# A change to a kernel

A Trainium2 kernel in Tile. Each change is traced through the code before it is run; then its result is given, and at the end why.

## The inputs

The reference program's inputs, by name, type and shape:

~~~text
L0_attn_x: float32 [2, 1024, 256]
L0_attn_Wq: float32 [256, 256]
L0_attn_Wk: float32 [256, 256]
L0_attn_Wv: float32 [256, 256]
L0_attn_Wp: float32 [256, 256]
L0_attn_bp: float32 [256]
L0_ffn_W_fc: float32 [1024, 256]
L0_ffn_W_proj: float32 [256, 1024]
L1_attn_wq_a: float32 [192, 256]
L1_attn_q_a_ln_w: float32 [192]
L1_attn_wq_b: float32 [3072, 192]
L1_attn_wkv_a: float32 [128, 256]
L1_attn_kv_a_ln_w: float32 [64]
L1_attn_wkv_b: float32 [4096, 64]
L1_attn_wo: float32 [256, 2048]
L1_ffn_w1: float32 [704, 256]
L1_ffn_w2: float32 [704, 256]
L1_ffn_w3: float32 [256, 704]
~~~

## The kernel

This version passes the check below. Parts that the changes do not touch are left out, as marked.

~~~python
from contextlib import ExitStack
import concourse.bass as bass
import concourse.tile as tile
from concourse import mybir
from concourse._compat import with_exitstack
from concourse.masks import make_identity
F32 = mybir.dt.float32
BF16 = mybir.dt.bfloat16
AF = mybir.ActivationFunctionType
ALU = mybir.AluOpType
AX = mybir.AxisListType
P = 128
B, S, E = 2, 1024, 256
NT = B * S // P
TB = S // P
KC = E // P
SC = 512
H0, D0 = 16, 16
HID0 = 1024
NH, NOPE, ROPE, VH = 16, 128, 64, 128
LQ, LKV = 192, 64
# ... lines 22 to 29 left out
def two_layers(ctx: ExitStack, tc: tile.TileContext, a: dict, out: bass.AP):
# ... lines 31 to 33 left out
    const = ctx.enter_context(tc.tile_pool(name="const", bufs=1))
    small = ctx.enter_context(tc.tile_pool(name="small", bufs=8))
    main = ctx.enter_context(tc.tile_pool(name="main", bufs=1))
    x_sb = main.tile([P, NT, E], F32, tag="x", name="x_sb")
    for g in range(4):
        nc.sync.dma_start(x_sb[:, 4 * g : 4 * g + 4, :], x_d[:, 4 * g : 4 * g + 4, :])
    ident = const.tile([P, P], F32, tag="ident", name="ident")
    make_identity(nc, ident)
    maskz = const.tile([P, SC], BF16, tag="maskz", name="maskz")
    nc.gpsimd.memset(maskz, 0.0)
    nc.gpsimd.affine_select(
        out=maskz[:, SC - P :], in_=maskz[:, SC - P :], compare_op=ALU.is_ge, fill=MASKED, base=0,
        pattern=[[-1, P]], channel_multiplier=1,
    )
    zeros = const.tile([P, 1], BF16, tag="zeros", name="zeros")
    nc.gpsimd.memset(zeros, 0.0)
    ones = const.tile([P, P], F32, tag="ones", name="ones")
    nc.gpsimd.memset(ones, 1.0)
    eps = {}
    for key, v in (("ln", 1e-5), ("rms0", 1.1920929e-07), ("rms1", 1e-6)):
        eps[key] = const.tile([P, 1], F32, tag=f"eps_{key}", name=f"eps_{key}")
        nc.gpsimd.memset(eps[key], v)
    turn = [0]
    def copy_out(dst, src, scale=None):
        turn[0] += 1
        if turn[0] % 2:
            if scale is None:
                nc.vector.tensor_copy(dst, src)
            else:
                nc.vector.tensor_scalar(dst, src, scale, None, ALU.mult)
        else:
            nc.scalar.activation(dst, src, AF.Copy, scale=1.0 if scale is None else scale)
    def layernorm_T(scratch, xnT, ps_bank):
        mv = scratch.tile([P, NT, 2], F32, tag="ln_mv", name="ln_mv")
        rstd = scratch.tile([P, NT], F32, tag="ln_rstd", name="ln_rstd")
        for g in range(4):
            for n in range(4 * g, 4 * g + 4):
                st = small.tile([P, 6], F32, tag="ln_st", name="ln_st")
                nc.vector.bn_stats(st, x_sb[:, n, :])
                nc.vector.bn_aggr(mv[:, n, :], st)
            r = rstd[:, 4 * g : 4 * g + 4]
            nc.scalar.activation(r, mv[:, 4 * g : 4 * g + 4, 1], AF.Sqrt, bias=eps["ln"])
            nc.vector.reciprocal(r, r)
            for n in range(4 * g, 4 * g + 4, 2):
                pt = ps_bank("t")
                for k in range(2):
                    xn = scratch.tile([P, E], F32, tag="xn", name="xn")
                    nc.vector.tensor_scalar(
                        xn, x_sb[:, n + k, :], mv[:, n + k, 0:1], rstd[:, n + k : n + k + 1],
                        ALU.subtract, ALU.mult,
                    )
                    for kc in range(KC):
                        nc.tensor.transpose(
                            pt[:, (2 * kc + k) * P : (2 * kc + k + 1) * P],
                            xn[:, kc * P : (kc + 1) * P], ident,
                        )
                copy_out(
# ... lines 91 to 121 stand in the diff
        stage = []
        for i in range(3):
            t = l0.tile([P, H0, GC], F32, tag=f"stage{i}", name=f"stage{i}")
            nc.gpsimd.memset(t, 0.0 if i == 0 else 1.0)
            stage.append(t)
        nmx = []
        for k in range(2):
            t = l0.tile([P, TB, P], F32, tag=f"nmx{k}", name=f"nmx{k}")
# ... lines 130 to 203 stand in the diff
                    pt[:, j * P : (j + 1) * P], vT[:, (4 * half + j) * P : (4 * half + j + 1) * P], ident
                )
            nc.scalar.copy(
                values[g][:, 4 * half : 4 * half + 4, :].rearrange("p j d -> p (j d)"), pt
            )
        def quad(t, c, rows=32):
            return t[32 * c : 32 * c + rows]
        MAXIMA = [(3, 0), (2, 0), (1, 0), (0, 0)] + [(i, 0) for i in range(4, 8)] + [
            (i, SC) for i in (7, 6, 5, 4)
        ]
        WEIGHTS = [(0, j) for j in range(4)] + [(1, j) for j in range(8)]
        WIDTH = [512, 384, 256, 128] + [512] * 4 + [512, 384, 256, 128]
# ... lines 216 to 222 stand in the diff
                nc.tensor.matmul(
                    t[:, :w], quad(q, c, D0)[:, i * P : (i + 1) * P], quad(k, c, D0)[:, k0 : k0 + w],
                    start=True, stop=True, tile_position=(32 * c, 0),
                )
                tiles.append(t)
            def reduce():
# ... lines 229 to 235 stand in the diff
                        )
                    else:
# ... lines 238 to 256 stand in the diff
                nc.tensor.matmul(
                    t[:, c % 2, :w], quad(k, c, D0 + 1)[:, j * P : (j + 1) * P],
                    quad(q, c, D0 + 1)[:, at : at + w],
                    start=True, stop=True, tile_position=(32 * c, 0),
                )
            def weights():
                nc.scalar.activation(p[:, pair[0] : pair[0] + 2, :w], t[:, :, :w], AF.Exp)
                if j >= 4 * iq:
                    nc.gpsimd.affine_select(
                        out=p[:, pair[0] : pair[0] + 2, :P], in_=p[:, pair[0] : pair[0] + 2, :P],
                        compare_op=ALU.is_ge, fill=0.0, base=0,
                        pattern=[[0, 2], [1, P]], channel_multiplier=-1,
                    )
            return weights
        def product(g, n, part):
# ... lines 272 to 282 stand in the diff
                    quad(box["o"], c)[:, SC - w + lo : SC - w + hi],
                    values[g][:, j, 32 * c : 32 * c + 32], p[:, c, lo:hi],
# ... lines 285 to 296 stand in the diff
                nc.tensor.transpose(pt[:, i * P : (i + 1) * P], o[:, i * P : (i + 1) * P], ident)
# ... lines 298 to 304 stand in the diff
            )
        def project_out(b, i):
# ... lines 307 to 313 stand in the diff
            def rest():
                po = ps_bank()
                for m in range(2):
                    nc.tensor.matmul(
                        po[:, :E], ctxT[:, m, :], wp[:, m, :], start=(m == 0), stop=(m == 1)
                    )
# ... lines 320 to 418 stand in the diff
        l1t = phase.enter_context(tc.tile_pool(name="l1t", bufs=2))
        big = phase.enter_context(tc.tile_pool(name="big", bufs=3))
        dram = scope.enter_context(tc.tile_pool(name="dram1", bufs=1, space=bass.MemoryType.DRAM))
        ps = phase.enter_context(tc.tile_pool(name="ps", bufs=2, space=bass.MemoryType.PSUM))
        def big_tile(shape, name):
            return big.tile(shape, F32, tag="big", name=name)
        def ps_wide():
            return ps.tile([P, 2 * SC], F32, tag="wide", name="ps_wide")
        def ps_bank(tag):
            return ps.tile([P, SC], F32, tag=tag, name=f"ps_{tag}")
        wa = l1t.tile([P, KC, LQ + LKV + ROPE], F32, tag="wa", name="wa", bufs=1)
        nc.sync.dma_start(wa, a["wa"])
        w1 = l1t.tile([P, KC, HID1P], F32, tag="w1", name="w1", bufs=1)
        nc.scalar.dma_start(w1, a["w1"])
        w2 = l1t.tile([P, KC, HID1P], F32, tag="w2", name="w2", bufs=1)
        nc.gpsimd.dma_start(w2, a["w2"])
        w3 = l1t.tile([P, HC1, E], F32, tag="w3", name="w3", bufs=1)
        nc.scalar.dma_start(w3, a["w3"])
        cosk = l1t.tile([P, TB, 32], F32, tag="cosk", name="cosk", bufs=1)
        nc.sync.dma_start(cosk, a["cosk"])
        sink = l1t.tile([P, TB, 32], F32, tag="sink", name="sink", bufs=1)
        nc.sync.dma_start(sink, a["sink"])
        lnq = l1t.tile([RC, 2], F32, tag="lnq", name="lnq", bufs=1)
        nc.sync.dma_start(lnq, a["lnq"])
        lnkv = l1t.tile([P, LKV], F32, tag="lnkv", name="lnkv", bufs=1)
        nc.sync.dma_start(lnkv, a["lnkv"])
        wpe = l1.tile([RC, 2, NPAIR, P], F32, tag="wpe", name="wpe")
        nc.gpsimd.dma_start(wpe, a["wpe"])
        xnT = main.tile([P, KC, B * S], F32, tag="xnT", name="xnT1")
        layernorm_T(l1t, xnT, ps_bank)
        qa = l1t.tile([P, NT, LQ], F32, tag="qa", name="qa", bufs=1)
        ckv = l1t.tile([P, NT, LKV + ROPE], F32, tag="ckv", name="ckv", bufs=1)
        ssq = l1t.tile([P, NT], F32, tag="ssq", name="ssq", bufs=1)
        ssk = l1t.tile([P, NT], F32, tag="ssk", name="ssk", bufs=1)
        for n in range(NT):
            pa = ps_bank("o")
            for kc in range(KC):
                nc.tensor.matmul(
                    pa[:, : LQ + LKV + ROPE], xnT[:, kc, n * P : (n + 1) * P], wa[:, kc, :],
                    start=(kc == 0), stop=(kc == KC - 1),
                )
            nc.vector.tensor_copy(qa[:, n, :], pa[:, :LQ])
            nc.vector.tensor_copy(ckv[:, n, :], pa[:, LQ : LQ + LKV + ROPE])
            jq = l1t.tile([P, LQ], F32, tag="sg", name="jq")
            nc.scalar.activation(jq, pa[:, :LQ], AF.Square, accum_out=ssq[:, n : n + 1])
            jk = l1t.tile([P, LKV], F32, tag="sg", name="jk")
            nc.scalar.activation(jk, pa[:, LQ : LQ + LKV], AF.Square, accum_out=ssk[:, n : n + 1])
        for ss, width in ((ssq, LQ), (ssk, LKV)):
            nc.scalar.activation(ss, ss, AF.Sqrt, bias=eps["rms1"], scale=1.0 / width)
            nc.vector.reciprocal(ss, ss)
        nc.vector.tensor_scalar(ssq, ssq, QK_SCALE, None, ALU.mult)
        def ternary1(w, key):
            n = w.shape[1]
            tot = small.tile([P, 1], F32, tag="tot", name="tot")
            nc.vector.tensor_reduce(tot, w, AX.X, ALU.add, apply_absolute_value=True)
            pt = ps_bank("t")
            nc.tensor.matmul(pt[:, 0:1], ones, tot, start=True, stop=True)
            th = small.tile([P, 2], F32, tag="th", name="th")
            nc.vector.tensor_scalar(
                th[:, 0:1], pt[:, 0:1], 1.0 / (HID1 * E), 1e-8, ALU.mult, ALU.add
            )
            nc.vector.tensor_scalar(th[:, 1:2], th[:, 0:1], -0.5, None, ALU.mult)
            nc.vector.tensor_scalar(th[:, 0:1], th[:, 0:1], 0.5, None, ALU.mult)
            neg = big_tile([P, n], f"neg_{key}")
            nc.gpsimd.tensor_scalar(neg, w, th[:, 1:2], None, ALU.is_lt)
            nc.vector.scalar_tensor_tensor(w, w, th[:, 0:1], neg, ALU.is_gt, ALU.subtract)
# ... lines 485 to 487 left out
        x1 = dram.tile([B * S, E], F32, tag="x1", name="x1")
        x1_d = x1.rearrange("(n p) e -> p n e", p=P)
        for n in range(B * S // SC):
            hid = big_tile([P, HC1, SC], f"hid_{n}")
            for hc in range(HC1):
                pw = ps_wide()
                for i, w in enumerate((w1, w2)):
                    for kc in range(KC):
                        nc.tensor.matmul(
                            pw[:, i * SC : (i + 1) * SC], w[:, kc, hc * P : (hc + 1) * P],
                            xnT[:, kc, n * SC : (n + 1) * SC],
                            start=(kc == 0), stop=(kc == KC - 1),
                        )
                sg = l1t.tile([P, SC], F32, tag="sg", name="sg")
                nc.scalar.activation(sg, pw[:, :SC], AF.Sigmoid)
                nc.vector.tensor_tensor(hid[:, hc, :], sg, pw[:, SC:], ALU.mult)
            for t in range(4):
                po = ps_bank("o")
                for hc in range(HC1):
                    nc.tensor.matmul(
                        po[:, :E], hid[:, hc, t * P : (t + 1) * P], w3[:, hc, :],
                        start=(hc == 0), stop=(hc == HC1 - 1),
                    )
                xt = x_sb[:, 4 * n + t, :]
                nc.vector.tensor_tensor(xt, xt, po[:, :E], ALU.add)
            nc.sync.dma_start(x1_d[:, 4 * n : 4 * n + 4, :], x_sb[:, 4 * n : 4 * n + 4, :])
        qnT = main.tile([RC, 2, B * S], F32, tag="xnT", name="qnT")
        for n in range(NT):
            nc.gpsimd.tensor_scalar(qa[:, n, :], qa[:, n, :], ssq[:, n : n + 1], None, ALU.mult)
        for n in range(0, NT, 4):
            for c in range(2):
                pt = ps_bank("t")
                for k in range(4):
                    nc.tensor.transpose(
                        pt[:RC, k * P : (k + 1) * P], qa[:, n + k, c * RC : (c + 1) * RC], ident
                    )
                nc.vector.tensor_scalar(
                    qnT[:, c, n * P : (n + 4) * P], pt[:RC, :], lnq[:, c : c + 1], None, ALU.mult
                )
        kv = l1t.tile([P, NT, LKV], F32, tag="kv", name="kv", bufs=1)
        for n in range(NT):
            nc.vector.scalar_tensor_tensor(
                kv[:, n, :], ckv[:, n, 0:LKV], ssk[:, n : n + 1], lnkv, ALU.mult, ALU.mult
# ... lines 531 to 533 left out
        for b in range(B):
            n0, n1 = b * TB, (b + 1) * TB
            even, odd = pe[:, n0:n1, :, 0], pe[:, n0:n1, :, 1]
            r = [l1t.tile([P, TB, 32], F32, tag=f"rk{i}", name=f"rk{i}", bufs=1) for i in range(4)]
            nc.gpsimd.tensor_tensor(r[0], even, cosk, ALU.mult)
            nc.gpsimd.tensor_tensor(r[1], odd, sink, ALU.mult)
            nc.gpsimd.tensor_tensor(r[2], odd, cosk, ALU.mult)
            nc.gpsimd.tensor_tensor(r[3], even, sink, ALU.mult)
            nc.gpsimd.tensor_tensor(ckv[:, n0:n1, LKV : LKV + 32], r[0], r[1], ALU.subtract)
            nc.gpsimd.tensor_tensor(ckv[:, n0:n1, LKV + 32 :], r[2], r[3], ALU.add)
        kT = l1.tile([P, B * S], F32, tag="kT", name="kT")
        for n in range(0, NT, 4):
            pt = ps_bank("t")
            for k in range(4):
                nc.tensor.transpose(pt[:, k * P : (k + 1) * P], ckv[:, n + k, :], ident)
# ... lines 549 to 558 left out
        for p in range(NPAIR):
# ... lines 560 to 562 left out
            ):
                t[key] = l1t.tile(shape, F32, tag=key, name=key)
                nc.sync.dma_start(t[key], a[key][:, 2 * p : 2 * p + 2, :])
            pm = ps_bank("t")
            for c in range(2):
                for hh in range(2):
                    at = c * P + hh * LKV
# ... lines 570 to 574 left out
            pv = ps_bank("t")
# ... lines 576 to 582 left out
        att = scope.enter_context(tc.tile_pool(name="att1", bufs=2))
# ... lines 584 to 590 left out
        def query_half(b, i, g):
            tok = slice((b * TB + i) * P, (b * TB + i + 1) * P)
            box = {}
            def begin():
                if g == 0:
                    qc[b, i] = att.tile([P, 2, 2, QP, P], F32, tag="qc", name="qc")
                    for key in ("cosq", "sinq"):
                        box[key] = att.tile([P, P], F32, tag=key, name=key)
                        nc.sync.dma_start(box[key], a[key][:, i * P : (i + 1) * P])
                    qc[b, i, "trig"] = box
                box.update(qc[b, i, "trig"])
            def project(key, w):
                def f(r):
                    if r == 0:
                        box[key] = bank("t")
                    for c in range(2):
                        nc.tensor.matmul(
                            box[key][:, r * P : (r + 1) * P], w[:, c, QP * g + r, :], qnT[:, c, tok],
                            start=(c == 0), stop=(c == 1),
                        )
                return [lambda r=r: f(r) for r in range(QP)]
            def rotate():
                pw = box["pe"]
# ... lines 614 to 620 left out
                for hh in range(2):
                    for x in range(2):
                        at = 64 * x + 32 * hh
# ... lines 624 to 643 left out
        def scores(s, h, n0):
            w = P * (s.i + 1)
            n1 = min(n0 + SC, w)
            if n0 == 0:
                s.p = att.tile([P, S], F32, tag="p", name="p", bufs=4)
                s.nmax = None
            sc = bank("s")
            nc.tensor.matmul(
                sc[:, : n1 - n0], qc[s.b, s.i][:, s.g, h // QP, h % QP, :],
                kT[:, s.b * S + n0 : s.b * S + n1], start=True, stop=True,
            )
            nmax = small.tile([P, 1], F32, tag="nmax", name="nmax")
            mask = maskz[:, SC - (n1 - n0) :] if n1 == w else zeros.to_broadcast([P, n1 - n0])
            nc.vector.tensor_tensor_reduce(
                s.p[:, n0:n1], sc[:, : n1 - n0], mask, -1.0, 3.0e38 if n0 == 0 else s.nmax,
                ALU.add, ALU.min, nmax,
            )
            s.nmax = nmax
            if n1 == w:
                p, rsum = s.p, s.rsum[:, h : h + 1]
                nc.scalar.activation(
                    p[:, :w], p[:, :w], AF.Exp, bias=nmax, scale=-1.0, accum_out=rsum
                )
# ... lines 667 to 676 left out
        def inverse_T(s):
            pr = bank("t")
# ... lines 679 to 684 left out
        def product(s, sb):
            if sb == 0:
                s.o = ps.tile([P, 4, SC], F32, tag="o", name="ps_o", bufs=1)
            for hh in range(2):
                for c in range(4):
                    nc.tensor.matmul(
                        s.o[64 * hh : 64 * hh + 64, c, : QP * 32],
                        vrep[32 * c : 32 * c + 32, s.b * 32 + sb, :],
                        s.pT[32 * c : 32 * c + 32, sb, QP * hh : QP * hh + QP, :],
                        start=(sb == 0), stop=(sb == s.nsb - 1), tile_position=(32 * c, 64 * hh),
                    )
# ... lines 696 to 702 left out
        def output(s0, s1):
            n = s0.b * TB + s0.i
            box = {}
            def f(r):
                if r == 0:
                    box["o"] = bank("t")
                    box["x"] = att.tile([P, E], F32, tag="xin", name="xin")
                    nc.sync.dma_start(box["x"], x1_d[:, n, :])
                nc.tensor.matmul(
                    box["o"][:, :E], (s0, s1)[r // QP].xT[:, r % QP, :], wvo[:, r, :],
                    start=(r == 0), stop=(r == NPAIR - 1),
                )
            def done():
# ... lines 716 to 718 left out
        with tc.manual_schedule():
            for g in range(2):
                begin, pe_, rot, lat, copy = query_half(*blocks[0], g)
# ... lines 722 to 731 left out
            for at in range(len(steps) + 2):
# ... lines 733 to 735 left out
                if s is not None and s.g == 0:
                    nxt = blocks[at // 2 + 1] if at // 2 + 1 < len(blocks) else None
                if prev is not None:
                    late[1].append(lambda: inverse(prev))
                if s is not None and nxt is not None:
                    begin, pe_, rot, lat, copy = query_half(*nxt, s.g)
# ... lines 742 to 745 left out
                if older is not None and older.g == 1:
                    ops, done = output(oldest, older)
# ... lines 748 to 768 left out
def _layout(i):
# ... lines 770 to 774 left out
    for key in ("q", "k", "v"):
        a[f"w{key}"] = rows_first(i[f"L0_attn_W{key}"].T)
    a["wp"] = rows_first(i["L0_attn_Wp"].T)
    a["bp"] = np.tile(i["L0_attn_bp"], (P, 1))
# ... lines 779 to 781 left out
    wb = i["L1_attn_wq_b"].reshape(NH, NOPE + ROPE, LQ)
# ... lines 783 to 792 left out
    for key in ("w1", "w2"):
# ... lines 794 to 821 left out
~~~

## The check

Each version is built for the chip and then run in the instruction-level simulator with its race detector on. The run must end, and the outputs must be finite and agree with the reference within bounds. A version can fail by a data race, a semaphore race, a deadlock, NaN or inf, wrong values, a read of memory that it has not written, or a refusal by the build. The simulator fills memory that was never written with NaN and refuses most reads of bytes that still belong to an earlier tile. Tile gives a tile its slot at its first write; tiles of one tag take their slots in the order in which the code first writes them, while other ready work may be reordered; a deadlock over slots is found when the kernel is built. The race detector takes semaphore waits and drains, with what follows from them, as order. Queue order serves between TensorE's matmuls and transposes, except in the row-tile case below; on another engine it does not order a compute instruction's write after an earlier compute instruction's read, whatever the distance. It also counts as data races, when nothing orders them, two engines on one PSUM bank and 32-partition quadrant, reads included; two matmuls from different row tiles of one tiling mode into one bank and quadrant; and two Pool instructions in which different Q7 cores both read or both write the same 16 partitions, the cores being counted from each operand's start partition. A wait on an engine's compute instruction covers its earlier compute instructions. Most reads of SBUF or PSUM bytes last written under another tensor's name are refused, padding included.

## Change 1, to the kernel above

~~~diff
--- before.py
+++ after.py
@@ -91,31 +91,30 @@
                     xnT[:, :, n * P : (n + 2) * P], pt.rearrange("p (c t) -> p c t", c=KC)
                 )
     with ExitStack() as scope:
-        w0 = scope.enter_context(tc.tile_pool(name="w0", bufs=1))
+        l0 = scope.enter_context(tc.tile_pool(name="l0", bufs=1))
+        l0t = scope.enter_context(tc.tile_pool(name="l0t", bufs=2))
         ps0 = scope.enter_context(tc.tile_pool(name="ps0", bufs=1, space=bass.MemoryType.PSUM))
-        phase = ExitStack()
-        l0 = phase.enter_context(tc.tile_pool(name="l0", bufs=1))
-        dram = phase.enter_context(tc.tile_pool(name="dram0", bufs=1, space=bass.MemoryType.DRAM))
-        first = ExitStack()
-        l0t = first.enter_context(tc.tile_pool(name="l0a", bufs=2))
+        dram = scope.enter_context(tc.tile_pool(name="dram0", bufs=1, space=bass.MemoryType.DRAM))
         NG = 4 * B
         GC = 4 * D0
         def ps_pair():
             return ps0.tile([P, 2, SC], F32, tag="s", name="ps_s", bufs=2)
-        def ps_bank(_=None):
+        def ps_bank():
             return ps0.tile([P, SC], F32, tag="m", name="ps_m", bufs=3)
+        def temp(name):
+            return l0t.tile([P, SC], F32, tag="temp", name=name, bufs=6)
         wqkv = l0.tile([P, 3, KC, E], F32, tag="wqkv", name="wqkv")
-        for i, key in enumerate(("wq", "wk", "wv")):
+        for i, key in ((1, "wk"), (0, "wq"), (2, "wv")):
             nc.scalar.dma_start(wqkv[:, i], a[key])
-        wp = w0.tile([P, KC, E], F32, tag="wp", name="wp")
+        wfc = l0.tile([P, KC, HID0], F32, tag="wfc", name="wfc")
+        nc.gpsimd.dma_start(wfc, a["wfc"])
+        wpr = l0.tile([P, HID0 // P, E], F32, tag="wpr", name="wpr")
+        nc.gpsimd.dma_start(wpr, a["wpr"])
+        wp = l0.tile([P, KC, E], F32, tag="wp", name="wp")
         nc.gpsimd.dma_start(wp, a["wp"])
-        bp = w0.tile([P, E], F32, tag="bp", name="bp")
+        bp = l0.tile([P, E], F32, tag="bp", name="bp")
         nc.gpsimd.dma_start(bp, a["bp"])
-        wfc = w0.tile([P, KC, HID0], F32, tag="wfc", name="wfc")
-        nc.gpsimd.dma_start(wfc, a["wfc"])
-        wpr = w0.tile([P, HID0 // P, E], F32, tag="wpr", name="wpr")
-        nc.gpsimd.dma_start(wpr, a["wpr"])
-        half1 = w0.tile([P, P], BF16, tag="half1", name="half1")
+        half1 = l0.tile([P, P], BF16, tag="half1", name="half1")
         nc.gpsimd.memset(half1, 0.0)
         nc.gpsimd.memset(half1[0:64, 0:64], 1.0)
         nc.gpsimd.memset(half1[64:128, 64:128], 1.0)
@@ -130,74 +129,99 @@
             nc.gpsimd.memset(t, 0.0)
             nmx.append(t)
         xnT = main.tile([P, KC, B * S], F32, tag="xnT", name="xnT0")
-        layernorm_T(l0t, xnT, ps_bank)
-        for n in range(NT):
-            nc.gpsimd.tensor_tensor(x_sb[:, n, :], x_sb[:, n, :], bp, ALU.add)
+        mv = l0.tile([P, NT, 2], F32, tag="ln_mv", name="ln_mv")
+        rstd = l0.tile([P, NT], F32, tag="ln_rstd", name="ln_rstd")
+        def ln_stats(g):
+            for n in range(4 * g, 4 * g + 4):
+                st = small.tile([P, 6], F32, tag="ln_st", name="ln_st")
+                nc.vector.bn_stats(st, x_sb[:, n, :])
+                nc.vector.bn_aggr(mv[:, n, :], st)
+            r = rstd[:, 4 * g : 4 * g + 4]
+            nc.scalar.activation(r, mv[:, 4 * g : 4 * g + 4, 1], AF.Sqrt, bias=eps["ln"])
+        def ln_rstd(g):
+            r = rstd[:, 4 * g : 4 * g + 4]
+            nc.vector.reciprocal(r, r)
+        def ln_turn(n):
+            pt = ps_bank()
+            for k in range(2):
+                xn = l0t.tile([P, E], F32, tag="xn", name="xn", bufs=3)
+                nc.vector.tensor_scalar(
+                    xn, x_sb[:, n + k, :], mv[:, n + k, 0:1], rstd[:, n + k : n + k + 1],
+                    ALU.subtract, ALU.mult,
+                )
+                for kc in range(KC):
+                    nc.tensor.transpose(
+                        pt[:, (2 * kc + k) * P : (2 * kc + k + 1) * P],
+                        xn[:, kc * P : (kc + 1) * P], ident,
+                    )
+            nc.scalar.copy(xnT[:, :, n * P : (n + 2) * P], pt.rearrange("p (c t) -> p c t", c=KC))
         def ternary(w):
-            n = w.shape[1]
-            wb = l0t.tile([P, n], BF16, tag="q_wb", name="q_wb")
-            nc.scalar.copy(wb, w)
-            ab = l0t.tile([P, n], BF16, tag="q_ab", name="q_ab")
-            nc.scalar.activation(ab, wb, AF.Abs)
-            tot = ps_bank()
-            nc.tensor.matmul(tot[:, :n], half1, ab, start=True, stop=True)
-            sc = l0t.tile([P, n], BF16, tag="q_sc", name="q_sc")
-            nc.vector.tensor_scalar(sc, tot[:, :n], 1.0 / 64, 1e-8, ALU.mult, ALU.max)
-            th = l0t.tile([P, n], F32, tag="q_th", name="q_th")
-            nc.gpsimd.tensor_scalar(th, sc, 0.5 + 1.0 / 512, None, ALU.mult)
-            pos = l0t.tile([P, n], F32, tag="q_pos", name="q_pos")
-            nc.vector.tensor_tensor(pos, wb, th, ALU.is_gt)
-            neg = l0t.tile([P, n], F32, tag="q_neg", name="q_neg")
-            nc.vector.scalar_tensor_tensor(neg, th, -1.0, wb, ALU.mult, ALU.is_gt)
-            nc.gpsimd.tensor_tensor(pos, pos, neg, ALU.subtract)
-            nc.gpsimd.tensor_tensor(pos, pos, sc, ALU.mult)
-            nc.gpsimd.tensor_tensor(pos, pos, w, ALU.subtract)
-            nc.gpsimd.tensor_tensor(w, w, pos, ALU.add)
-        rows = {}
-        def project(b, i, m):
-            proj = l0.tile([P, S], F32, tag="proj", name=f"proj{i}_{b}_{m}", bufs=3)
-            pw = ps_pair()
-            for n in range(2):
-                at = b * S + n * SC
+            t = {}
+            def begin():
+                t["wb"] = l0t.tile([P, SC], BF16, tag="q_wb", name="q_wb", bufs=1)
+                nc.scalar.copy(t["wb"], w)
+                t["ab"] = l0t.tile([P, SC], BF16, tag="q_ab", name="q_ab", bufs=1)
+                nc.scalar.activation(t["ab"], t["wb"], AF.Abs)
+            def scale():
+                tot = ps_bank()
+                nc.tensor.matmul(tot, half1, t["ab"], start=True, stop=True)
+                t["sc"] = l0t.tile([P, SC], BF16, tag="q_sc", name="q_sc", bufs=1)
+                nc.vector.tensor_scalar(t["sc"], tot, 1.0 / 64, 1e-8, ALU.mult, ALU.max)
+                t["th"] = temp("q_th")
+                nc.gpsimd.tensor_scalar(t["th"], t["sc"], 0.5 + 1.0 / 512, None, ALU.mult)
+            def pick():
+                pos = temp("q_pos")
+                nc.vector.tensor_tensor(pos, t["wb"], t["th"], ALU.is_gt)
+                neg = temp("q_neg")
+                nc.vector.scalar_tensor_tensor(neg, t["th"], -1.0, t["wb"], ALU.mult, ALU.is_gt)
+                nc.gpsimd.tensor_tensor(pos, pos, neg, ALU.subtract)
+                nc.gpsimd.tensor_tensor(pos, pos, t["sc"], ALU.mult)
+                nc.gpsimd.tensor_tensor(pos, pos, w, ALU.subtract)
+                nc.gpsimd.tensor_tensor(w, w, pos, ALU.add)
+            return begin, scale, pick
+        rows, pend = {}, {}
+        def project(b, i, m, n=None):
+            if (b, i, m) not in pend:
+                pend[b, i, m] = ps_pair()
+            pw = pend[b, i, m]
+            for k in range(2) if n is None else (n,):
+                at = b * S + k * SC
                 for kc in range(KC):
                     nc.tensor.matmul(
-                        pw[:, n, :], wqkv[:, i, kc, m * P : (m + 1) * P],
+                        pw[:, k, :], wqkv[:, i, kc, m * P : (m + 1) * P],
                         xnT[:, kc, at : at + SC], start=(kc == 0), stop=(kc == KC - 1),
                     )
-            copy_out(proj, pw.rearrange("p n s -> p (n s)"), 0.25 if i == 0 else None)
+        def project_done(b, i, m):
+            pw = pend.pop((b, i, m)).rearrange("p n s -> p (n s)")
+            proj = l0t.tile([P, S], F32, tag="four", name=f"proj{i}_{b}_{m}", bufs=4)
+            if m:
+                nc.scalar.activation(proj, pw, AF.Copy, scale=0.25 if i == 0 else 1.0)
+            elif i == 0:
+                nc.vector.tensor_scalar(proj, pw, 0.25, None, ALU.mult)
+            else:
+                nc.vector.tensor_copy(proj, pw)
             if m == 0:
                 rows[b, i] = dram.tile([2 * P, S], F32, tag=f"rows{b}{i}", name=f"rows{b}{i}")
             nc.sync.dma_start(rows[b, i][m * P : (m + 1) * P, :], proj)
-        for i in (1, 0, 2):
-            for m in range(2):
-                project(0, i, m)
-        for c in range(KC):
-            for h in range(2):
-                ternary(wfc[:, c, h * SC : (h + 1) * SC])
-        for c in range(4):
-            ternary(wpr[:, 2 * c : 2 * c + 2, :].rearrange("p c e -> p (c e)"))
-        first.close()
-        l0t = phase.enter_context(tc.tile_pool(name="l0t", bufs=2))
         heads, values = {}, {}
-        def gather(g):
+        def gather(g, i):
             b, h4 = divmod(g, 4)
-            got = []
-            for i in (1, 0, 2):
-                st = stage[i]
-                src = rows[b, i].rearrange("(j d) t -> d j t", d=D0)
-                for c in range(4):
-                    at = 256 * c + GC * h4
-                    nc.sync.dma_start(st[32 * c : 32 * c + D0], src[:, :, at : at + GC])
-                t = l0t.tile([P, S], F32, tag=f"head{i}", name=f"head{i}_{g}", bufs=2 if i == 2 else 3)
-                (nc.vector if g == 0 and i < 2 else nc.gpsimd).tensor_copy(
-                    t.rearrange("p (t j) -> p t j", j=H0), st.rearrange("p j t -> p t j")
-                )
-                got.append(t)
-            heads[g] = got
+            st = stage[i]
+            src = rows[b, i].rearrange("(j d) t -> d j t", d=D0)
+            for c in range(4):
+                at = 256 * c + GC * h4
+                nc.sync.dma_start(st[32 * c : 32 * c + D0], src[:, :, at : at + GC])
+            t = l0t.tile([P, S], F32, tag=f"head{i}", name=f"head{i}_{g}", bufs=1 if i == 2 else 3)
+            to, fro = t.rearrange("p (t j) -> p t j", j=H0), st.rearrange("p j t -> p t j")
+            if g == 0 and i == 1:
+                nc.vector.tensor_copy(to, fro)
+            else:
+                nc.gpsimd.tensor_copy(to, fro)
+            heads[g, i] = t
         def turn_values(g, half):
             if half == 0:
                 values[g] = l0t.tile([P, TB, P], F32, tag="v", name=f"v_{g}")
-            vT = heads[g][2]
+            vT = heads[g, 2]
             pt = ps_bank()
             for j in range(4):
                 nc.tensor.transpose(
@@ -216,7 +240,7 @@
         def maxima(g, n, pair):
             i, k0 = MAXIMA[n]
             w = WIDTH[n]
-            k, q, _ = heads[g]
+            k, q = heads[g, 1], heads[g, 0]
             tiles = []
             for c in pair:
                 t = ps_bank()
@@ -229,7 +253,7 @@
                 for c, t in zip(pair, tiles):
                     dst = nmx[g % 2][:, i, 32 * c + D0 : 32 * c + D0 + 1]
                     if k0 + w == (i + 1) * P:
-                        junk = l0t.tile([P, SC], F32, tag="junk", name="junk")
+                        junk = temp("junk")
                         nc.vector.tensor_tensor_reduce(
                             junk[:, :w], t[:, :w], maskz[:, SC - w :], -1.0, dst if k0 else 3.0e38,
                             ALU.add, ALU.min, dst,
@@ -238,19 +262,20 @@
                         nc.vector.tensor_reduce(dst, t[:, :w], AX.X, ALU.max, negate=True)
             return reduce
         def finish(g, half):
-            q = heads[g][1][:, half * SC : (half + 1) * SC]
+            q = heads[g, 0][:, half * SC : (half + 1) * SC]
             pt = ps_bank()
             for i in range(4):
                 nc.tensor.transpose(pt[:, i * P : (i + 1) * P], nmx[g % 2][:, 4 * half + i, :], ident)
             nc.vector.tensor_tensor(q, q, pt, ALU.add)
-        held, box, ctx_n = {}, {}, {}
+        held, box = {}, {}
+        ctx_n = l0.tile([P, TB, E], F32, tag="ctx_n", name="ctx_n")
         def scores(g, n, pair):
             iq, j = WEIGHTS[n]
-            k, q, _ = heads[g]
+            k, q = heads[g, 1], heads[g, 0]
             w = WIDTH[n]
             at = (4 * iq + 4) * P - w
             if (g, n) not in held:
-                held[g, n] = l0t.tile([P, 4, SC], F32, tag="p", name="p", bufs=4)
+                held[g, n] = l0t.tile([P, 4, SC], F32, tag="p", name="p", bufs=3)
             p = held[g, n]
             t = ps_pair()
             for c in pair:
@@ -272,11 +297,11 @@
             iq, j = WEIGHTS[n]
             w = WIDTH[n]
             cut = w // 2 if w > 256 and j else w
-            lo, hi = ((0, cut), (cut, w))[part]
+            lo, hi = {0: (0, cut), 1: (cut, w), None: (0, w)}[part]
             if lo == hi:
                 return
             p = held[g, n]
-            if j == 0 and part == 0:
+            if j == 0 and lo == 0:
                 box["o"] = ps0.tile([P, SC], F32, tag="o", name="ps_o")
             for c in range(4):
                 nc.tensor.matmul(
@@ -285,12 +310,10 @@
                     start=(j == 0), stop=(j == 4 * iq + 3), tile_position=(0, 32 * c),
                 )
         def take(g, iq):
-            box["oT", g, iq] = l0t.tile([P, SC], F32, tag="oT", name="oT")
+            box["oT", g, iq] = temp("oT")
             nc.scalar.copy(box["oT", g, iq], box["o"])
         def close(g, iq):
             b, h4 = divmod(g, 4)
-            if iq == 0 and h4 == 0:
-                ctx_n[b] = l0.tile([P, TB, E], F32, tag=f"ctx_n{b}", name=f"ctx_n{b}")
             o = box.pop(("oT", g, iq))
             pt = ps_bank()
             for i in range(4):
@@ -298,7 +321,7 @@
             got = pt.rearrange("p (i c r) -> p i c r", i=4, c=4)
             rinv = l0t.tile([P, 4, 4], F32, tag="rinv0", name="rinv0")
             nc.vector.reciprocal(rinv, got[:, :, :, D0])
-            to = ctx_n[b][:, 4 * iq : 4 * iq + 4, :].rearrange("p i (c h d) -> p i c h d", c=4, h=4)
+            to = ctx_n[:, 4 * iq : 4 * iq + 4, :].rearrange("p i (c h d) -> p i c h d", c=4, h=4)
             nc.vector.tensor_tensor(
                 to[:, :, :, h4, :], got[:, :, :, :D0],
                 rinv.unsqueeze(3).to_broadcast([P, 4, 4, D0]), ALU.mult,
@@ -307,7 +330,7 @@
             pt = ps_bank()
             for m in range(2):
                 nc.tensor.transpose(
-                    pt[:, m * P : (m + 1) * P], ctx_n[b][:, i, m * P : (m + 1) * P], ident
+                    pt[:, m * P : (m + 1) * P], ctx_n[:, i, m * P : (m + 1) * P], ident
                 )
             ctxT = l0t.tile([P, 2, P], F32, tag="ctxT", name="ctxT")
             nc.scalar.copy(ctxT.rearrange("p m t -> p (m t)"), pt[:, : 2 * P])
@@ -320,99 +343,177 @@
                 xt = x_sb[:, b * TB + i, :]
                 nc.vector.tensor_tensor(xt, xt, po[:, :E], ALU.add)
             return rest
+        NH0 = HID0 // P
+        def ffn(n):
+            f = {}
+            def up(hc):
+                if hc == 0:
+                    f["acc"] = l0t.tile([P, SC], F32, tag="acc", name="acc")
+                if hc % 2 == 0:
+                    f["h", hc // 2] = l0t.tile([P, 2, SC], F32, tag="four", name="hT", bufs=4)
+                ph = ps_bank()
+                for kc in range(KC):
+                    nc.tensor.matmul(
+                        ph, wfc[:, kc, hc * P : (hc + 1) * P], xnT[:, kc, n * SC : (n + 1) * SC],
+                        start=(kc == 0), stop=(kc == KC - 1),
+                    )
+                h = f["h", hc // 2][:, hc % 2, :]
+                r = temp("relu")
+                nc.scalar.activation(r, ph, AF.Relu)
+                nc.vector.tensor_tensor(h, r, r, ALU.mult)
+                if hc == 0:
+                    nc.gpsimd.tensor_tensor(f["acc"], h, h, ALU.mult)
+                else:
+                    sq = temp("sq")
+                    nc.gpsimd.tensor_tensor(sq, h, h, ALU.mult)
+                    nc.gpsimd.tensor_tensor(f["acc"], f["acc"], sq, ALU.add)
+            def stat():
+                pr = ps_bank()
+                for t in range(4):
+                    nc.tensor.matmul(
+                        pr[:, t : t + 1], f["acc"][:, t * P : (t + 1) * P], ones[:, 0:1],
+                        start=True, stop=True,
+                    )
+                f["rn"] = small.tile([P, 4], F32, tag="rn", name="rn")
+                nc.scalar.activation(f["rn"], pr[:, 0:4], AF.Sqrt, bias=eps["rms0"], scale=1.0 / HID0)
+                nc.vector.reciprocal(f["rn"], f["rn"])
+            def down(t):
+                po = ps_bank()
+                for hc in range(NH0):
+                    nc.tensor.matmul(
+                        po[:, :E], f["h", hc // 2][:, hc % 2, t * P : (t + 1) * P], wpr[:, hc, :],
+                        start=(hc == 0), stop=(hc == NH0 - 1),
+                    )
+                if t == 0:
+                    stat()
+                xt = x_sb[:, 4 * n + t, :]
+                nc.vector.scalar_tensor_tensor(
+                    xt, po[:, :E], f["rn"][:, t : t + 1], xt, ALU.mult, ALU.add
+                )
+            return [(1.7, lambda hc=hc: up(hc)) for hc in range(NH0)] + [
+                (3.4, lambda t=t: down(t)) for t in range(4)
+            ]
+        fill = [x for n in range(B * S // SC) for x in ffn(n)]
+        weight_steps = []
+        for w in [wfc[:, c, h * SC : (h + 1) * SC] for h in range(2) for c in range(KC)] + [
+            wpr[:, 2 * c : 2 * c + 2, :].rearrange("p c e -> p (c e)") for c in range(4)
+        ]:
+            weight_steps += ternary(w)
         with tc.manual_schedule():
-            gather(0)
-            gather(1)
-            rest = None
+            ln_stats(0)
+            ln_stats(1)
+            ln_rstd(0)
+            ln_turn(0)
+            ln_turn(2)
+            project(0, 1, 0, 0)
+            project(0, 1, 1, 0)
+            ln_rstd(1)
+            ln_turn(4)
+            ln_turn(6)
+            for m in range(2):
+                project(0, 1, m, 1)
+                project_done(0, 1, m)
+            for m in range(2):
+                project(0, 0, m)
+                project_done(0, 0, m)
+            gather(0, 1)
+            gather(0, 0)
+            ln_stats(2)
+            ln_stats(3)
+            ln_rstd(2)
+            ln_turn(8)
+            ln_turn(10)
+            for m in range(2):
+                project(0, 2, m)
+                project_done(0, 2, m)
+            gather(0, 2)
+            ln_rstd(3)
+            ln_turn(12)
+            ln_turn(14)
+            gather(1, 1)
+            gather(1, 0)
+            todo = [(1, i, m) for i in (1, 0, 2) for m in range(2)]
+            for k in todo[:2]:
+                project(*k)
+                project_done(*k)
+            rest, credit = None, 0.0
             for g in range(-1, NG + 1):
+                this, nxt = 0 <= g < NG, g + 1 < NG
                 for n in range(12 if g < NG else 2):
-                    this, nxt = 0 <= g < NG, g + 1 < NG
-                    todo = []
-                    for a_, b_ in (((0, 1), (2, 3)), ((2, 3), (0, 1))):
-                        after = []
-                        if nxt:
-                            after.append(maxima(g + 1, n, a_))
+                    k = 12 * g + n - 2
+                    pv = (lambda part: product(k // 12, k % 12, part)) if 0 <= k < 12 * NG else None
+                    more = False
+                    if this:
+                        credit += 1.25 * (0.5 + WIDTH[n] / 768)
+                        more = bool(fill) and credit > 0.5 * fill[0][0]
+                    if g == -1:
+                        for pair in ((0, 1), (2, 3)):
+                            maxima(0, n, pair)()
+                    elif nxt:
+                        for part, (a_, b_) in enumerate((((0, 1), (2, 3)), ((2, 3), (0, 1)))):
+                            after = [maxima(g + 1, n, a_), scores(g, n, b_)]
+                            for f in after:
+                                f()
+                            if pv and not more:
+                                pv(part)
+                            elif pv and part == 0:
+                                pv(None)
+                    else:
                         if this:
-                            after.append(scores(g, n, b_))
-                        for f in after:
-                            f()
-                        k = 12 * g + n - 2
-                        if 0 <= k < 12 * NG:
-                            product(k // 12, k % 12, a_[0] // 2)
-                            if a_[0] and k % 12 in (3, 11):
-                                take(k // 12, (k % 12) // 8)
-                    if n == 0 and 0 <= g and g + 2 < NG:
-                        gather(g + 2)
-                    if g == -1 and n % 2 == 0:
-                        project(1, (1, 0, 2)[n // 4], n // 2 % 2)
-                    if nxt and n == 6:
-                        finish(g + 1, 0)
-                    if this and n == 1:
-                        finish(g, 1)
-                    if (nxt or g == -1) and n in (8, 10):
-                        turn_values(g + 1, (n - 8) // 2)
-                    if this and n == 6:
-                        close(g, 0)
-                    if n == 1 and g > 0:
-                        done = g - 1
-                    if n == 2 and 0 < g < NG:
-                        close(g - 1, 1)
+                            after = [scores(g, n, pair) for pair in ((2, 3), (0, 1))]
+                            for f in after:
+                                f()
+                        pv(None)
+                    if k >= 0 and k % 12 in (3, 11):
+                        take(k // 12, (k % 12) // 8)
+                    if more:
+                        cost, f = fill.pop(0)
+                        credit -= cost
+                        f()
                     if rest is not None:
                         rest()
                         rest = None
-                    if 4 <= g < 8 and n in (4, 9):
-                        at = 2 * (g - 4) + (n == 9)
+                    if g == -1:
+                        if n % 2 == 0 and len(todo) > 2:
+                            k_ = todo.pop(2)
+                            project(*k_)
+                            project_done(*k_)
+                        for t in range(NT * n // 12, NT * (n + 1) // 12):
+                            nc.gpsimd.tensor_tensor(x_sb[:, t, :], x_sb[:, t, :], bp, ALU.add)
+                    if g <= 0:
+                        weight_steps.pop(0)()
+                    if this and n == 0 and g + 2 < NG:
+                        gather(g + 2, 1)
+                        gather(g + 2, 0)
+                    if this and n == 1:
+                        finish(g, 1)
+                    if nxt and n == 6:
+                        finish(g + 1, 0)
+                    if nxt and n in (8, 10):
+                        turn_values(g + 1, (n - 8) // 2)
+                    if n == 11 and g + 2 < NG:
+                        gather(g + 2, 2)
+                    if this and n == 6:
+                        close(g, 0)
+                    if 0 < g < NG and n == 2:
+                        close(g - 1, 1)
+                    if g == 4 and n in (3, 4, 5, 7, 8, 9, 10):
+                        at = {3: 0, 4: 1, 5: 2, 7: 4, 8: 5, 9: 6, 10: 7}[n]
                         rest = project_out(0, at)
+                        if n == 5:
+                            rest()
+                            rest = project_out(0, 3)
             close(NG - 1, 1)
             for i in range(TB):
                 f = project_out(B - 1, i)
                 if rest is not None:
                     rest()
                 rest = f
+                if fill:
+                    fill.pop(0)[1]()
             rest()
-        phase.close()
-        l0t = scope.enter_context(tc.tile_pool(name="ffn0", bufs=2))
-        NH0 = HID0 // P
-        for n in range(B * S // SC):
-            hT = l0t.tile([P, NH0, SC], F32, tag="hT", name=f"hT_{n}")
-            pm = ps0.tile([P, SC], F32, tag="o", name="ps_o")
-            for hc in range(NH0):
-                ph = ps_bank()
-                for kc in range(KC):
-                    nc.tensor.matmul(
-                        ph, wfc[:, kc, hc * P : (hc + 1) * P], xnT[:, kc, n * SC : (n + 1) * SC],
-                        start=(kc == 0), stop=(kc == KC - 1),
-                    )
-                r = l0t.tile([P, SC], F32, tag="relu", name="relu")
-                nc.scalar.activation(r, ph, AF.Relu)
-                nc.vector.tensor_tensor(hT[:, hc, :], r, r, ALU.mult)
-                sq = l0t.tile([P, SC], F32, tag="sq", name="sq")
-                nc.gpsimd.tensor_tensor(sq, hT[:, hc, :], hT[:, hc, :], ALU.mult)
-                nc.tensor.matmul(
-                    pm[0:1, :], ones[:, 0:1], sq, start=(hc == 0), stop=(hc == NH0 - 1)
-                )
-            row = l0t.tile([1, SC], F32, tag="row", name="row")
-            nc.vector.tensor_copy(row, pm[0:1, :])
-            pr = ps_bank()
-            for t in range(4):
-                nc.tensor.matmul(
-                    pr[:, t : t + 1], row[:, t * P : (t + 1) * P], ones[0:1, 0:1],
-                    start=True, stop=True,
-                )
-            rn = l0t.tile([P, 4], F32, tag="rn", name="rn")
-            nc.scalar.activation(rn, pr[:, 0:4], AF.Sqrt, bias=eps["rms0"], scale=1.0 / HID0)
-            nc.vector.reciprocal(rn, rn)
-            for t in range(4):
-                po = ps_pair()[:, 0, :]
-                for hc in range(NH0):
-                    nc.tensor.matmul(
-                        po[:, :E], hT[:, hc, t * P : (t + 1) * P], wpr[:, hc, :],
-                        start=(hc == 0), stop=(hc == NH0 - 1),
-                    )
-                xt = x_sb[:, 4 * n + t, :]
-                nc.vector.scalar_tensor_tensor(
-                    xt, po[:, :E], rn[:, t : t + 1], xt, ALU.mult, ALU.add
-                )
+            while fill:
+                fill.pop(0)[1]()
     with ExitStack() as scope:
         l1 = scope.enter_context(tc.tile_pool(name="l1", bufs=1))
         phase = ExitStack()
~~~

### Trace

1. Hunks in order.
- Pools: w0, l0, l0a and ffn0 become l0 (bufs 1) and l0t (bufs 2). New tag "temp" has 6 slots. wk loads before wq.
- LayerNorm 0 splits into ln_stats, ln_rstd and ln_turn. ternary splits into begin, scale and pick. project gains an n argument and `pend`, and project_done writes tag "four" (4).
- gather takes i; head2 has 1 slot. junk and oT move to "temp". "p" drops from 4 slots to 3. ctx_n becomes one tile for both batches. product accepts part None.
- The ffn becomes closures in `fill`, with `acc` and a per-token `stat`.
- The manual block now holds LayerNorm, projections, weight steps, fill and the attention loop. The old ffn block is removed.

2. Space in PSUM: "s" is 2 x 2 banks, "m" is 3, "o" is 1. That makes 8 of 8.

3. Space in SBUF, bytes per partition.
- main: 16384 + 16384 = 32768.
- l0: wqkv 6144, wfc 8192, wpr 8192, wp 2048, bp 1024, half1 256, stage 12288, nmx 8192, mv and rstd 192, ctx_n 8192, which is 54720.
- l0t: temp 12288, xn 3072, q_* 3072, four 16384, heads 28672, v 8192, p 24576, rinv 128, ctxT 2048, acc 4096, which is 102528.
- The sum is 190016, and const and small add a few KiB. The Trainium skill gives about 208 KiB usable, so there is room.

4. Does a projection read xnT before it is written? `project(0, 1, 0, 0)` reads columns 0:512, written by ln_turn(0) and ln_turn(2). The n=1 half follows ln_turn(4) and (6). Batch 1 projections, `todo[:2]`, come after ln_turn(14). The two `pend` tiles hold both "s" slots until project_done(0,1,0) and (0,1,1); no other "s" tile is opened between. Then `todo.pop(2)` runs at n = 0, 2, 4, 6 of g = -1, four times, leaving two entries. All six batch 1 row tiles exist before gather(4, ·) at g = 2.

5. x_sb against the bias add: the g = -1 loop covers t from `NT*n//12` to `NT*(n+1)//12`, which is 0..15 once each, after every ln_turn in program order. Later adds by project_out and down are ordered on the same tile by Tile's dependencies.

6. Are weights ternary before use? The list has 8 chunks x 3 = 24 steps, one popped per n for g = -1 and g = 0. The four wfc chunks finish at g = -1, n = 11; the first up comes at g = 0, n = 0. The wpr chunks finish at g = 0, n = 11. Could down run inside g = 0? Credit for g = 0 totals 1.25 x (6 + 4608/768) = 15. By hand the ups fall at n = 0, 1, 3, 4, 6, 7, 8, 9, costing 13.6. Credit at n = 11 is 1.4, under the needed 0.5 x 3.4 = 1.7. The first down therefore falls in g = 1, after all wpr steps.

7. "p" with 3 slots: iteration n first writes p_n and then multiplies p_{n-2}. The live tiles are n-2, n-1 and n. p_{n-3} had its last product in iteration n-1, whether by two parts or by `pv(None)`. The sequence k = 12g + n - 2 crosses g boundaries without a gap, so three slots suffice.

8. Heads: head2 of g+1 is read by turn_values at n = 8 and 10; `gather(g + 2, 2)` comes at n = 11. At g = -1 that is gather(1, 2), after turn_values(0, ·). head0 and head1 hold g, g+1 and g+2 from n = 0, exactly 3, since scores(g-1) has ended. "v" holds two: v of g-1 ends at n = 1 of g, and v of g+1 starts at n = 8.

9. Is single ctx_n overwritten too early? Batch 1 first writes it in `close(4, 0)` at g = 4, n = 6, rows 0..3. project_out(0, 0..2) fall at n = 3, 4, 5, and n = 5 also calls `project_out(0, 3)`, whose transposes precede that close. Rows 4..7 are transposed at n = 7..10; close(4, 1) is at g = 5, n = 2. close(3, 1) at g = 4, n = 2 precedes all of them. The deferred `rest` reads only ctxT. The reuse closes on program order plus Tile's write-after-read waits.

10. "temp" with 6 slots: can a long-lived th starve others? th lives from scale at n to pick at n+1. Between them up to four junk tiles, an oT and relu/sq appear. Each junk is dead after its reduce, relu and sq die inside up, and oT lives one iteration. Simultaneously live tiles stay at about five or fewer. Slots come from a free pool, so a long-lived tile does not block its later neighbours. q_wb, q_ab and q_sc with one slot each are rewritten only after the previous pick.

11. "four": project tiles all precede g = 0. Each ffn then opens four hT tiles, dead after down(3), before the next ffn's up(0). "m": down(0) holds po while stat takes pr, two of three; maxima takes two and reduces at once.

12. Does the new norm match the old one? acc sums h*h over hc; matmuls of acc slices against `ones[:, 0:1]` sum over partitions into pr[:, t], one token per partition. Each has start and stop, and nothing accumulates across the four columns, so clearing the bank's bits does no harm. rn is written in down(0) before its first use. Pool touches only SBUF.

13. product: `box["o"]` is opened when j == 0 and lo == 0; cut equals w there, so part 1 returns. With `more`, part 0 issues the whole width and part 1 nothing. `take` at k % 12 in (3, 11) follows the last product in either arrangement, before the next j == 0. At g = 8, k = 94 and 95 use `pv(None)`, then close(7, 1).

14. Total fill cost is 108.8 against about 120 of credit, and the tail loop drains any rest, so no ffn step is lost. Lambdas bind hc and t by default; pv uses k in its own iteration.

15. The riskiest access is batch 1's write to the shared ctx_n at g = 4, n = 6. It closes on the extra `rest = project_out(0, 3)` at n = 5. No fault stands; the remaining doubt is slot order for "temp" and lines left out. The forecast is a pass.

Verdict before the run: it passes the check (chance of passing: 82 in 100).

### Result

The version passed the check. It also gave the right result on a Trainium2 chip.

## Why change 1 passed

A near version was refused by the build:

~~~text
AssertionError: scalar_tensor_tensor: in0 and in1 cannot both be in PSUM; an instruction reads at most one non-scalar input from PSUM (copy one to SBUF first)
  line 918, in kernel: two_layers(tc, args, out)
  line 470, in two_layers: f()
  line 391, in <lambda>: return [(1.7, lambda hc=hc: up(hc)) for hc in range(NH0)] + [
  line 361, in up: nc.vector.scalar_tensor_tensor(h, ph, 0.0, ph, ALU.max, ALU.mult)
~~~

From that version to this one:

~~~diff
--- before.py
+++ after.py
@@ -359,5 +359,7 @@
                     )
                 h = f["h", hc // 2][:, hc % 2, :]
-                nc.vector.scalar_tensor_tensor(h, ph, 0.0, ph, ALU.max, ALU.mult)
+                r = temp("relu")
+                nc.scalar.activation(r, ph, AF.Relu)
+                nc.vector.tensor_tensor(h, r, r, ALU.mult)
                 if hc == 0:
                     nc.gpsimd.tensor_tensor(f["acc"], h, h, ALU.mult)
~~~

The easiest place to break was the squared ReLU in `up(hc)`. The matmul result `ph` comes from `ps_bank()`, which is PSUM, and it has to be multiplied by itself. The near version did that in one VectorE instruction, `nc.vector.scalar_tensor_tensor(h, ph, 0.0, ph, ALU.max, ALU.mult)`, with both tensor inputs in PSUM. The builder's message states the rule: "an instruction reads at most one non-scalar input from PSUM". The Trainium skill's PSUM page gives the same limit for VectorE, and adds that a second PSUM input reads as zeros with no error; that version's behaviour on a chip is not run.

This version reads `ph` once. `nc.scalar.activation(r, ph, AF.Relu)` moves it into the SBUF tile `r = temp("relu")`, and `nc.vector.tensor_tensor(h, r, r, ALU.mult)` has both inputs in SBUF. The other two-input VectorE instructions on PSUM mix memories; for example, `finish` adds `pt` to `q`, `down` pairs `po` with `xt`, and `reduce` pairs `t` with `maskz`.

The extra `temp` slot fits. In program order at most about four of the six are live (`th`, `pos`, `neg` and `oT` at g = 0, n = 5). The single `ctx_n` holds because `rest = project_out(0, 3)` at n = 5 transposes row 3 before `close(4, 0)` at n = 6.

The trace in hindsight. The forecast was right. One count is off: step 4 speaks of six batch 1 row tiles, but `rows[1, i]` are three tiles, each filled by two projections; the order that the step states still holds. Steps 6, 7 and 9 carry it: the eight ups at g = 0 and the credit of 1.4 at n = 11 recount, as do the 24 weight steps, the three `p` tiles and the `ctx_n` rows. The space sum of 190016 bytes also recounts. The gap is step 12: it says that Pool touches only SBUF but does not test the VectorE operands in `up`, the very place where the near version was refused. Step 10 leaned on slots coming from a free pool and on "about five or fewer" live tiles; the pass settles that this build finds no slot deadlock.

To carry over. When a fused elementwise step takes a matmul result, count how many tensor inputs of each VectorE instruction lie in PSUM: squaring a PSUM tile on VectorE, by multiplying it by itself, needs a copy in SBUF first, and that copy's slot has to be counted in its tag.
